# Mixture-of-experts layer rewritten from dense per-expert evaluation to sorted slots, with scatter and gather through DRAM

A Trainium2 kernel in Tile, reviewed for correctness before it was run.

## The reference

~~~python
import numpy as np
import jax
import jax.numpy as jnp
def _softmax(x, axis=-1):
    return jax.nn.softmax(x, axis=axis)
def _gelu(x):
    return jax.nn.gelu(x, approximate=True)
def _silu(x):
    return jax.nn.silu(x)
def _sigmoid(x):
    return jax.nn.sigmoid(x)
def _layernorm(x, axis=-1, eps=1e-05):
    m = jnp.mean(x, axis=axis, keepdims=True)
    v = jnp.var(x, axis=axis, keepdims=True)
    return (x - m) / jnp.sqrt(v + eps)
def _scatter_add(tgt, idx, src, axis=0):
    return tgt.at[idx].add(src)
def _segment_sum(src, seg, n):
    return jax.ops.segment_sum(src, seg, n)
kernel_name = 'mk_prb_d1_jaxref_r4_178328'
def setup_inputs(seed: int=0):
    np.random.seed(seed)
    _w = jnp.asarray
    def _L0_attn_setup():
        import jax, jax.numpy as jnp
        import numpy as np
        B, T, C = (64, 64, 256)
        N_HEAD, HEAD_SIZE, KV_RANK = (16, 64, 128)
        BLOCK_SIZE = 64
        key = jax.random.key(seed)
        ks = jax.random.split(key, 5)
        HD = N_HEAD * HEAD_SIZE
        def init(k, shape):
            fan_in = shape[0]
            bound = 1.0 / np.sqrt(fan_in)
            return jax.random.uniform(k, shape, jnp.float32, -bound, bound)
        return {'x': jax.random.normal(ks[0], (B, T, C), jnp.float32), 'w_kv_down': init(ks[1], (C, KV_RANK)), 'w_kv_up': init(ks[2], (KV_RANK, 2 * HD)), 'w_q': init(ks[3], (C, HD)), 'w_out': init(ks[4], (HD, C))}
    _L0_attn_in = _L0_attn_setup()
    def _L0_ffn_setup():
        import jax, jax.numpy as jnp
        import numpy as np
        H = 256
        I = 128
        E = 8
        K = 2
        SI = I * 2
        B, S = (2, 256)
        def _mlp(x, gw, uw, dw):
            return jax.nn.silu(x @ gw.T) * (x @ uw.T) @ dw.T
        key = jax.random.key(seed)
        ks = jax.random.split(key, 9)
        s = 0.02
        return {'x': jax.random.normal(ks[0], (B, S, H), jnp.float32), 'gate_w': jax.random.normal(ks[1], (E, H), jnp.float32) * s, 'lb_bias': jnp.zeros((E,), jnp.float32), 'expert_gate_w': jax.random.normal(ks[2], (E, I, H), jnp.float32) * s, 'expert_up_w': jax.random.normal(ks[3], (E, I, H), jnp.float32) * s, 'expert_down_w': jax.random.normal(ks[4], (E, H, I), jnp.float32) * s, 'shared_gate_w': jax.random.normal(ks[5], (SI, H), jnp.float32) * s, 'shared_up_w': jax.random.normal(ks[6], (SI, H), jnp.float32) * s, 'shared_down_w': jax.random.normal(ks[7], (H, SI), jnp.float32) * s}
    _L0_ffn_in = _L0_ffn_setup()
    _d = {'L0_attn_x': _L0_attn_in['x'], 'L0_attn_w_kv_down': _L0_attn_in['w_kv_down'], 'L0_attn_w_kv_up': _L0_attn_in['w_kv_up'], 'L0_attn_w_q': _L0_attn_in['w_q'], 'L0_attn_w_out': _L0_attn_in['w_out'], 'L0_ffn_gate_w': _L0_ffn_in['gate_w'], 'L0_ffn_lb_bias': _L0_ffn_in['lb_bias'], 'L0_ffn_expert_gate_w': _L0_ffn_in['expert_gate_w'], 'L0_ffn_expert_up_w': _L0_ffn_in['expert_up_w'], 'L0_ffn_expert_down_w': _L0_ffn_in['expert_down_w'], 'L0_ffn_shared_gate_w': _L0_ffn_in['shared_gate_w'], 'L0_ffn_shared_up_w': _L0_ffn_in['shared_up_w'], 'L0_ffn_shared_down_w': _L0_ffn_in['shared_down_w']}
    _x0 = _d['L0_attn_x']
    _d['L0_attn_x'] = jax.random.normal(jax.random.fold_in(jax.random.key(seed), 1), (8, 512, 256), dtype=_x0.dtype)
    del _x0
    return _d
def reference(L0_attn_x, L0_attn_w_kv_down, L0_attn_w_kv_up, L0_attn_w_q, L0_attn_w_out, L0_ffn_gate_w, L0_ffn_lb_bias, L0_ffn_expert_gate_w, L0_ffn_expert_up_w, L0_ffn_expert_down_w, L0_ffn_shared_gate_w, L0_ffn_shared_up_w, L0_ffn_shared_down_w):
    def _L0_attn_ref(x, w_kv_down, w_kv_up, w_q, w_out):
        import jax, jax.numpy as jnp
        import numpy as np
        B, T, C = (64, 64, 256)
        N_HEAD, HEAD_SIZE, KV_RANK = (16, 64, 128)
        BLOCK_SIZE = 64
        Bx, Tx, Cx = x.shape
        HD = N_HEAD * HEAD_SIZE
        latent_kv = x @ w_kv_down
        kv = latent_kv @ w_kv_up
        k, v = (kv[..., :HD], kv[..., HD:])
        k = k.reshape(Bx, Tx, N_HEAD, HEAD_SIZE)
        v = v.reshape(Bx, Tx, N_HEAD, HEAD_SIZE)
        q = (x @ w_q).reshape(Bx, Tx, N_HEAD, HEAD_SIZE)
        scale = HEAD_SIZE ** (-0.5)
        att = jnp.einsum('bqhd,bkhd->bhqk', q, k) * scale
        causal = jnp.tril(jnp.ones((Tx, Tx), dtype=bool))
        att = jnp.where(causal, att, -jnp.inf)
        att = jax.nn.softmax(att, axis=-1)
        y = jnp.einsum('bhqk,bkhd->bqhd', att, v)
        y = y.reshape(Bx, Tx, HD)
        return y @ w_out
    def _L0_ffn_ref(x, gate_w, lb_bias, expert_gate_w, expert_up_w, expert_down_w, shared_gate_w, shared_up_w, shared_down_w):
        import jax, jax.numpy as jnp
        import numpy as np
        H = 256
        I = 128
        E = 8
        K = 2
        SI = I * 2
        B, S = (2, 256)
        def _mlp(x, gw, uw, dw):
            return jax.nn.silu(x @ gw.T) * (x @ uw.T) @ dw.T
        b, s, h = x.shape
        xf = x.reshape(-1, h)
        logits = xf @ gate_w.T + lb_bias
        scores = jax.nn.sigmoid(logits.astype(jnp.float32))
        topw, topi = jax.lax.top_k(scores, K)
        topw = (topw / (topw.sum(-1, keepdims=True) + 1e-08)).astype(x.dtype)
        out = jnp.zeros_like(xf)
        for e in range(E):
            m = topi == e
            sel = m.any(axis=-1)
            cnt = m.sum()
            wmean = (topw * m).sum() / jnp.maximum(cnt, 1).astype(topw.dtype)
            y = _mlp(xf, expert_gate_w[e], expert_up_w[e], expert_down_w[e])
            out = out + jnp.where(sel[:, None], y * wmean, jnp.zeros((), x.dtype))
        out = out.reshape(b, s, h)
        out = out + _mlp(x, shared_gate_w, shared_up_w, shared_down_w)
        return out
    x = L0_attn_x
    xn = _layernorm(x, axis=-1)
    x = x + _L0_attn_ref(xn, L0_attn_w_kv_down, L0_attn_w_kv_up, L0_attn_w_q, L0_attn_w_out) + _L0_ffn_ref(xn, L0_ffn_gate_w, L0_ffn_lb_bias, L0_ffn_expert_gate_w, L0_ffn_expert_up_w, L0_ffn_expert_down_w, L0_ffn_shared_gate_w, L0_ffn_shared_up_w, L0_ffn_shared_down_w)
    return x
_drawn_inputs = setup_inputs
def setup_inputs(seed=0):
    import zlib
    import numpy as np
    out = dict(_drawn_inputs(seed))
    spreads = {'L0_ffn_lb_bias': (0.0, 0.8)}
    factors = {'L0_attn_w_q': 32.606,
     'L0_ffn_gate_w': 7.838,
     'L0_ffn_expert_gate_w': 6.781,
     'L0_ffn_expert_up_w': 6.696,
     'L0_ffn_expert_down_w': 6.707,
     'L0_ffn_shared_gate_w': 3.38,
     'L0_ffn_shared_up_w': 3.345,
     'L0_ffn_shared_down_w': 3.349,
     'L0_attn_w_kv_down': 4.183,
     'L0_attn_w_kv_up': 3.732,
     'L0_attn_w_out': 3.748}
    for name, (base, spread) in spreads.items():
        noise = np.random.default_rng([zlib.crc32(name.encode()), seed]).standard_normal(out[name].shape)
        drawn = base * np.exp(spread * noise) if base else spread * noise
        out[name] = jnp.asarray(drawn.astype(out[name].dtype))
    for name, factor in factors.items():
        out[name] = (out[name] * factor).astype(out[name].dtype)
    return out
~~~

## The kernel before

This version passed the check below.

~~~python
from contextlib import ExitStack
import concourse.bass as bass
import concourse.tile as tile
from concourse import mybir
from concourse.bass import ds, ts
from concourse.masks import make_identity
from concourse._compat import with_exitstack
F32 = mybir.dt.float32
AF = mybir.ActivationFunctionType
ALU = mybir.AluOpType
AX = mybir.AxisListType
PSUM = bass.MemoryType.PSUM
DRAM = bass.MemoryType.DRAM
P = 128
MASKED = 1.0e30
NO_MIN = 3.0e38
@with_exitstack
def kernel_body(
    ctx: ExitStack,
    tc: tile.TileContext,
    x: bass.AP,
    w_kv_down: bass.AP,
    w_kv_up: bass.AP,
    w_q: bass.AP,
    w_out: bass.AP,
    gate_w: bass.AP,
    lb_bias: bass.AP,
    eg_w: bass.AP,
    eu_w: bass.AP,
    ed_w: bass.AP,
    sg_w: bass.AP,
    su_w: bass.AP,
    sd_w: bass.AP,
    out: bass.AP,
):
    nc = tc.nc
    B, T, C = x.shape
    NCC = C // P
    R = w_kv_down.shape[1]
    HD = w_q.shape[1]
    D = 64
    H = HD // D
    NPAIR = H // 2
    E = gate_w.shape[2]
    I = eg_w.shape[3]
    NS = sd_w.shape[1]
    NT = B * T
    NTILE = NT // P
    NQ = T // P
    VH = 8
    assert R == P and I == P and C == 256 and T == 512
    QSCALE = -(float(D) ** -0.5)
    HN = NTILE // 2
    const = ctx.enter_context(tc.tile_pool(name="const", bufs=1))
    attw = ctx.enter_context(tc.tile_pool(name="attw", bufs=1))
    big = ctx.enter_context(tc.tile_pool(name="big", bufs=1))
    rt = ctx.enter_context(tc.tile_pool(name="rt", bufs=1))
    dram = ctx.enter_context(tc.tile_pool(name="dram", bufs=1, space=DRAM))
    vp = ctx.enter_context(tc.tile_pool(name="vp", bufs=2))
    qkp = ctx.enter_context(tc.tile_pool(name="qkp", bufs=2))
    small = ctx.enter_context(tc.tile_pool(name="small", bufs=4))
    ps_big = ctx.enter_context(tc.tile_pool(name="ps_big", bufs=2, space=PSUM))
    ps_pt = ctx.enter_context(tc.tile_pool(name="ps_pt", bufs=2, space=PSUM))
    ps_mm = ctx.enter_context(tc.tile_pool(name="ps_mm", bufs=2, space=PSUM))
    xf = x.rearrange("b t c -> (b t) c")
    outf = out.rearrange("b t c -> (b t) c")
    xs = big.tile([P, NTILE, C], F32, name="xs")
    xnT = big.tile([P, NCC, NT], F32, name="xnT")
    LB = NTILE // 8
    for k in range(8):
        nc.sync.dma_start(
            xs[:, ts(k, LB), :],
            xf[ts(k, LB * P), :].rearrange("(n p) c -> p n c", p=P),
        )
    gate_sb = const.tile([P, NCC, E], F32, name="gate_sb")
    nc.scalar.dma_start(gate_sb, gate_w)
    lb_sb = const.tile([P, E], F32, name="lb_sb")
    nc.scalar.dma_start(lb_sb, lb_bias.broadcast_to([P, E]))
    ident = const.tile([P, P], F32, name="ident")
    make_identity(nc, ident)
    ones = const.tile([P, P], F32, name="ones")
    nc.gpsimd.memset(ones, 1.0)
    mask = const.tile([P, T], F32, name="mask")
    nc.gpsimd.memset(mask, 0.0)
    nc.gpsimd.affine_select(
        out=mask[:, T - P :],
        in_=mask[:, T - P :],
        compare_op=ALU.is_ge,
        fill=MASKED,
        base=0,
        pattern=[[-1, P]],
        channel_multiplier=1,
    )
    rank = const.tile([P, E], F32, name="rank")
    for e in range(E):
        nc.gpsimd.memset(rank[:, e : e + 1], float(E - e))
    ffn = ExitStack()
    ffw = ffn.enter_context(tc.tile_pool(name="ffw", bufs=1))
    hp = ffn.enter_context(tc.tile_pool(name="hp", bufs=12))
    sgp = ffn.enter_context(tc.tile_pool(name="sgp", bufs=2))
    ln = ffn.enter_context(ExitStack())
    lnp = ln.enter_context(tc.tile_pool(name="lnp", bufs=3))
    sg_sb = ffw.tile([P, NCC, NS * P], F32, name="sg_sb")
    nc.scalar.dma_start(sg_sb, sg_w)
    su_sb = ffw.tile([P, NCC, NS * P], F32, name="su_sb")
    nc.scalar.dma_start(su_sb, su_w)
    eg_sb = ffw.tile([P, NCC, E, I], F32, name="eg_sb")
    nc.scalar.dma_start(eg_sb, eg_w)
    eu_sb = ffw.tile([P, NCC, E, I], F32, name="eu_sb")
    nc.scalar.dma_start(eu_sb, eu_w)
    ed_sb = ffw.tile([P, E, C], F32, name="ed_sb")
    nc.scalar.dma_start(ed_sb, ed_w)
    sd_sb = ffw.tile([P, NS, C], F32, name="sd_sb")
    nc.scalar.dma_start(sd_sb, sd_w)
    wkd_sb = attw.tile([P, NCC, R], F32, name="wkd_sb")
    nc.sync.dma_start(wkd_sb, w_kv_down.rearrange("(c p) r -> p c r", p=P))
    wkv_sb = attw.tile([P, 2 * HD], F32, name="wkv_sb")
    nc.sync.dma_start(wkv_sb, w_kv_up)
    wq_sb = attw.tile([P, NCC, HD], F32, name="wq_sb")
    nc.sync.dma_start(wq_sb, w_q.rearrange("(c p) m -> p c m", p=P))
    wo_sb = attw.tile([P, NPAIR, C], F32, name="wo_sb")
    nc.sync.dma_start(wo_sb, w_out.rearrange("(k p) c -> p k c", p=P))
    ps_lg = ps_pt.tile([P, NTILE, E], F32, tag="pt", name="ps_lg")
    for k in range(8):
        mv = lnp.tile([P, LB, 2], F32, name="mv")
        for j in range(LB):
            st = lnp.tile([P, 6], F32, name="st")
            nc.vector.bn_stats(st, xs[:, k * LB + j, :])
            nc.vector.bn_aggr(mv[:, j, :], st)
        ve = lnp.tile([P, LB], F32, name="ve")
        nc.vector.tensor_scalar_add(ve, mv[:, :, 1], 1e-5)
        sd = lnp.tile([P, LB], F32, name="sd")
        nc.scalar.activation(sd, ve, AF.Sqrt)
        r0 = lnp.tile([P, LB], F32, name="r0")
        nc.vector.reciprocal(r0, sd)
        r2 = lnp.tile([P, LB], F32, name="r2")
        nc.vector.tensor_mul(r2, r0, r0)
        nc.vector.tensor_mul(r2, r2, ve)
        nc.vector.tensor_scalar(r2, r2, -0.5, 1.5, ALU.mult, ALU.add)
        rstd = lnp.tile([P, LB], F32, name="rstd")
        nc.vector.tensor_mul(rstd, r0, r2)
        for j2 in range(LB // 2):
            n0 = k * LB + 2 * j2
            ps_t = ps_mm.tile([P, NCC, 2 * P], F32, tag="mm", name="ps_t")
            for u in range(2):
                j = 2 * j2 + u
                xn = lnp.tile([P, C], F32, name="xn")
                nc.vector.tensor_scalar(
                    xn, xs[:, n0 + u, :], mv[:, j, 0:1], rstd[:, j : j + 1],
                    ALU.subtract, ALU.mult,
                )
                for cc in range(NCC):
                    nc.tensor.transpose(ps_t[:, cc, ts(u, P)], xn[:, ts(cc, P)], ident)
            nc.scalar.copy(xnT[:, :, ds(n0 * P, 2 * P)], ps_t)
            for u in range(2):
                n = n0 + u
                for cc in range(NCC):
                    nc.tensor.matmul(
                        ps_lg[:, n, :], xnT[:, cc, ts(n, P)], gate_sb[:, cc, :],
                        start=(cc == 0), stop=(cc == NCC - 1),
                    )
    ln.close()
    cbp = ffn.enter_context(tc.tile_pool(name="cbp", bufs=3))
    def bc_e(a):
        return a.unsqueeze(1).broadcast_to([P, NTILE, E])
    def bc_n(a):
        return a.unsqueeze(2).broadcast_to([P, NTILE, E])
    sc = rt.tile([P, NTILE, E], F32, name="sc")
    nc.vector.tensor_tensor(sc, ps_lg, bc_e(lb_sb), ALU.add)
    nc.scalar.activation(sc, sc, AF.Sigmoid)
    tmp = rt.tile([P, NTILE, E], F32, name="tmp")
    top, sel = [], []
    for k in range(2):
        m = rt.tile([P, NTILE], F32, name=f"top{k}")
        nc.vector.tensor_reduce(m, sc, AX.X, ALU.max)
        nc.vector.tensor_tensor(tmp, sc, bc_n(m), ALU.is_equal)
        nc.vector.tensor_tensor(tmp, tmp, bc_e(rank), ALU.mult)
        key = rt.tile([P, NTILE], F32, name=f"key{k}")
        nc.vector.tensor_reduce(key, tmp, AX.X, ALU.max)
        s = rt.tile([P, NTILE, E], F32, name=f"sel{k}")
        nc.vector.tensor_tensor(s, tmp, bc_n(key), ALU.is_equal)
        if k == 0:
            nc.vector.scalar_tensor_tensor(sc, s, -4.0, sc, ALU.mult, ALU.add)
        top.append(m)
        sel.append(s)
    wsum = rt.tile([P, NTILE], F32, name="wsum")
    nc.vector.tensor_tensor(wsum, top[0], top[1], ALU.add)
    nc.vector.tensor_scalar_add(wsum, wsum, 1e-8)
    nc.vector.reciprocal(wsum, wsum)
    for k in range(2):
        nc.vector.tensor_tensor(top[k], top[k], wsum, ALU.mult)
    stat = rt.tile([P, 2 * E], F32, name="stat")
    nc.vector.tensor_tensor(sc, sel[0], bc_n(top[0]), ALU.mult)
    nc.vector.tensor_tensor(tmp, sel[1], bc_n(top[1]), ALU.mult)
    nc.vector.tensor_tensor(sc, sc, tmp, ALU.add)
    nc.vector.tensor_tensor(sel[0], sel[0], sel[1], ALU.add)
    nc.vector.tensor_reduce(stat[:, 0:E], sc.rearrange("p n e -> p e n"), AX.X, ALU.add)
    nc.vector.tensor_reduce(stat[:, E:], sel[0].rearrange("p n e -> p e n"), AX.X, ALU.add)
    ps_st = ps_mm.tile([P, 2 * E], F32, tag="mm", name="ps_st")
    nc.tensor.matmul(ps_st, ones, stat, start=True, stop=True)
    cnt = rt.tile([P, E], F32, name="cnt")
    nc.vector.tensor_scalar_max(cnt, ps_st[:, E:], 1.0)
    nc.vector.reciprocal(cnt, cnt)
    wmean = rt.tile([P, E], F32, name="wmean")
    nc.vector.tensor_tensor(wmean, ps_st[:, 0:E], cnt, ALU.mult)
    coef = rt.tile([P, 2, E, HN], F32, name="coef")
    for h in range(2):
        nc.vector.tensor_tensor(
            coef[:, h],
            sel[0][:, ts(h, HN), :].rearrange("p n e -> p e n"),
            wmean.unsqueeze(2).broadcast_to([P, E, HN]),
            ALU.mult,
        )
    ps_c = ps_mm.tile([P, 2, P], F32, tag="mm", name="ps_c")
    for h in range(2):
        nc.tensor.transpose(ps_c[:, h, :], coef[:, h].rearrange("p e n -> p (e n)"), ident)
    coefT = rt.tile([P, 2, P], F32, name="coefT")
    nc.vector.tensor_copy(coefT, ps_c)
    coef_d = dram.tile([2, E, HN * P], F32, name="coef_d")
    for h in range(2):
        nc.sync.dma_start(
            coef_d[h].rearrange("e (n t) -> (e n) t", t=P), coefT[:, h, :]
        )
    def ffn_down(b, hs):
        for tt in range(NQ):
            n = b * NQ + tt
            ps_d = ps_pt.tile([P, C], F32, tag="pt", name="ps_d")
            for u, h in enumerate(hs):
                w = sd_sb[:, u, :] if u < NS else ed_sb[:, u - NS, :]
                nc.tensor.matmul(
                    ps_d, h[:, ts(tt, P)], w, start=(u == 0), stop=(u == len(hs) - 1)
                )
            nc.vector.tensor_tensor(xs[:, n, :], ps_d, xs[:, n, :], ALU.add)
    pending = None
    for b in range(B):
        hs = []
        for u in range(NS + E):
            e = u - NS
            ps_gu = ps_big.tile([P, 2, T], F32, tag="big", name="ps_gu")
            for v, (ws, we) in enumerate(((sg_sb, eg_sb), (su_sb, eu_sb))):
                for cc in range(NCC):
                    nc.tensor.matmul(
                        ps_gu[:, v, :],
                        ws[:, cc, ts(u, P)] if e < 0 else we[:, cc, e, :],
                        xnT[:, cc, ts(b, T)],
                        start=(cc == 0), stop=(cc == NCC - 1),
                    )
            sg = sgp.tile([P, T], F32, name="sg")
            nc.scalar.activation(sg, ps_gu[:, 0, :], AF.Silu)
            if e >= 0:
                cb = cbp.tile([P, T], F32, name="cb")
                row = coef_d[b * NQ // HN, e : e + 1, ds((b * NQ) % HN * P, T)]
                nc.sync.dma_start(cb, row.broadcast_to([P, T]))
                nc.gpsimd.tensor_tensor(sg, sg, cb, ALU.mult)
            h = hp.tile([P, T], F32, name="h")
            nc.vector.tensor_tensor(h, ps_gu[:, 1, :], sg, ALU.mult)
            hs.append(h)
            if u == 1 and pending is not None:
                ffn_down(*pending)
        pending = (b, hs)
    ffn_down(*pending)
    ffn.close()
    ptp = ctx.enter_context(tc.tile_pool(name="ptp", bufs=4))
    pp = ctx.enter_context(tc.tile_pool(name="pp", bufs=4))
    sump = ctx.enter_context(tc.tile_pool(name="sump", bufs=3))
    rbp = ctx.enter_context(tc.tile_pool(name="rbp", bufs=3))
    rowp = ctx.enter_context(tc.tile_pool(name="rowp", bufs=4, space=DRAM))
    ytp = ctx.enter_context(tc.tile_pool(name="ytp", bufs=NPAIR + 3))
    op = ctx.enter_context(tc.tile_pool(name="op", bufs=3))
    lats, qks, vs, pts, rss, rbs = {}, {}, {}, {}, {}, {}
    yTs: dict = {}
    def latent(b):
        ps = ps_mm.tile([P, T], F32, tag="mm", name="ps_lat")
        for cc in range(NCC):
            nc.tensor.matmul(
                ps, wkd_sb[:, cc, :], xnT[:, cc, ts(b, T)],
                start=(cc == 0), stop=(cc == NCC - 1),
            )
        lat = qkp.tile([P, T], F32, name="lat")
        nc.scalar.copy(lat, ps)
        lats[b] = lat
    def values(b, g):
        v = vp.tile([P, NQ, VH * D], F32, name="v")
        for j in range(NQ):
            ps = ps_mm.tile([P, VH * D], F32, tag="mm", name="ps_v")
            nc.tensor.matmul(
                ps,
                lats[b][:, ts(j, P)],
                wkv_sb[:, ds(HD + g * VH * D, VH * D)],
                start=True, stop=True,
            )
            nc.any.tensor_copy(v[:, j, :], ps)
        vs[b, g] = v
    def queries_keys(b, p):
        ps = ps_mm.tile([P, T], F32, tag="mm", name="ps_q")
        for cc in range(NCC):
            nc.tensor.matmul(
                ps, wq_sb[:, cc, ts(p, P)], xnT[:, cc, ts(b, T)],
                start=(cc == 0), stop=(cc == NCC - 1),
            )
        q = qkp.tile([P, T], F32, name="q")
        nc.vector.tensor_scalar_mul(q, ps, QSCALE)
        ps = ps_mm.tile([P, T], F32, tag="mm", name="ps_k")
        nc.tensor.matmul(ps, wkv_sb[:, ts(p, P)], lats[b], start=True, stop=True)
        k = qkp.tile([P, T], F32, name="k")
        nc.scalar.copy(k, ps)
        qks[b, p] = (q, k)
    def scores(b, p, i):
        q, k = qks[b, p]
        n = (i + 1) * P
        ps = ps_big.tile([P, 2, T], F32, tag="big", name="ps_s")
        for j in range(2):
            nc.tensor.matmul(
                ps[:, j, :n], q[ts(j, D), ts(i, P)], k[ts(j, D), :n],
                start=True, stop=True,
            )
        pr = pp.tile([P, 2, T], F32, name="pr")
        if i == 0:
            rss[b, p] = sump.tile([P, 2, NQ], F32, name="rs")
        rs = rss[b, p]
        for j in range(2):
            mn = small.tile([P, 1], F32, name="mn")
            nc.vector.tensor_tensor_reduce(
                out=ps[:, j, :n], in0=ps[:, j, :n], in1=mask[:, T - n :],
                scale=1.0, scalar=NO_MIN, op0=ALU.add, op1=ALU.min, accum_out=mn,
            )
            nc.scalar.activation(
                pr[:, j, :n], ps[:, j, :n], AF.Exp, bias=mn, scale=-1.0,
                accum_out=rs[:, j, i : i + 1],
            )
        if i == NQ - 1:
            inverse_sums(b, p, rs)
        return pr
    def inverse_sums(b, p, rs):
        ri = sump.tile([P, 2, NQ], F32, name="ri")
        nc.vector.reciprocal(ri, rs)
        row = rowp.tile([2, T], F32, name="row")
        nc.sync.dma_start(row.rearrange("j (i q) -> q j i", q=P), ri)
        rb = rbp.tile([P, T], F32, name="rb")
        for j in range(2):
            nc.sync.dma_start(rb[ts(j, D), :], row[j : j + 1, :].broadcast_to([D, T]))
        rbs[b, p] = rb
    def transposed(b, p, i, pr):
        n = (i + 1) * P
        if i == 0:
            pts[b, p] = [ptp.tile([P, NQ, T], F32, name="pt") for _ in range(2)]
        for j in range(2):
            ps = ps_pt.tile([P, T], F32, tag="pt", name="ps_pt")
            for c in range(i + 1):
                nc.tensor.transpose(ps[:, ts(c, P)], pr[:, j, ts(c, P)], ident)
            to = pts[b, p][j][:, : i + 1, ts(i, P)]
            of = ps[:, :n].rearrange("p (c q) -> p c q", q=P)
            if j == 0:
                nc.vector.tensor_copy(to, of)
            else:
                nc.scalar.copy(to, of)
    def weighted(b, p):
        ps = ps_mm.tile([P, T], F32, tag="mm", name="ps_y")
        for c in range(NQ):
            for j in range(2):
                h = 2 * p + j
                nc.tensor.matmul(
                    ps[ts(j, D), c * P :],
                    vs[b, h // VH][:, c, ts(h % VH, D)],
                    pts[b, p][j][:, c, c * P :],
                    start=(c == 0), stop=(c == NQ - 1),
                )
        yT = ytp.tile([P, T], F32, name="yT")
        nc.scalar.copy(yT, ps)
        nc.gpsimd.tensor_tensor(yT, yT, rbs[b, p], ALU.mult)
        yTs[b, p] = yT
    def project(b):
        for tt in range(NQ):
            n = b * NQ + tt
            ps = ps_mm.tile([P, C], F32, tag="mm", name="ps_o")
            for p in range(NPAIR):
                nc.tensor.matmul(
                    ps, yTs[b, p][:, ts(tt, P)], wo_sb[:, p, :],
                    start=(p == 0), stop=(p == NPAIR - 1),
                )
            o = op.tile([P, C], F32, name="o")
            nc.vector.tensor_tensor(o, ps, xs[:, n, :], ALU.add)
            nc.sync.dma_start(outf[ts(n, P), :], o)
    units = [(b, p, i) for b in range(B) for p in range(NPAIR) for i in range(NQ)]
    PG = VH // 2
    latent(0)
    values(0, 0)
    queries_keys(0, 0)
    LAG = 2
    probs: list = []
    PLAG = 2
    for t in range(len(units) + LAG + 1 + PLAG):
        if t < len(units):
            b, p, i = units[t]
            probs.append((b, p, i, scores(b, p, i)))
        if LAG < t <= len(units) + LAG and units[t - LAG - 1][2] == NQ - 1:
            weighted(*units[t - LAG - 1][:2])
        last = t - LAG - 1 - PLAG
        if last >= 0 and units[last][1:] == (NPAIR - 1, NQ - 1):
            project(units[last][0])
        if LAG <= t < len(units) + LAG:
            transposed(*probs.pop(0))
        if t + NQ < len(units):
            b1, p1, _ = units[t + NQ]
            if i == 0 and p1 == 0:
                latent(b1)
            if i == 1:
                queries_keys(b1, p1)
            if i == 2 and p1 % PG == 0:
                values(b1, p1 // PG)
def kernel(**inputs):
    import numpy as np
    import concourse.bacc as bacc
    from concourse.bass_utils import run_bass_kernel_spmd as run
    def chunked(w):
        w = np.moveaxis(np.asarray(w), -1, 0)
        return np.moveaxis(w.reshape(w.shape[0] // P, P, *w.shape[1:]), 0, 1)
    a = {k: np.asarray(v) for k, v in inputs.items()}
    arrays = {
        "x": a["L0_attn_x"],
        "w_kv_down": a["L0_attn_w_kv_down"],
        "w_kv_up": a["L0_attn_w_kv_up"],
        "w_q": a["L0_attn_w_q"],
        "w_out": a["L0_attn_w_out"],
        "gate_w": chunked(a["L0_ffn_gate_w"]),
        "lb_bias": a["L0_ffn_lb_bias"].reshape(1, -1),
        "eg_w": chunked(a["L0_ffn_expert_gate_w"]),
        "eu_w": chunked(a["L0_ffn_expert_up_w"]),
        "ed_w": np.transpose(a["L0_ffn_expert_down_w"], (2, 0, 1)),
        "sg_w": chunked(a["L0_ffn_shared_gate_w"]),
        "su_w": chunked(a["L0_ffn_shared_up_w"]),
        "sd_w": chunked(a["L0_ffn_shared_down_w"]),
    }
    nc = bacc.Bacc("TRN2", target_bir_lowering=False, num_devices=1)
    in_map, args = {}, []
    for name, arr in arrays.items():
        arr = np.ascontiguousarray(arr)
        in_map[f"in_{name}_dram"] = arr
        args.append(
            nc.dram_tensor(
                f"in_{name}_dram", arr.shape, mybir.dt.from_np(arr.dtype), kind="ExternalInput"
            ).ap()
        )
    shape = a["L0_attn_x"].shape
    args.append(nc.dram_tensor("out_0_dram", shape, F32, kind="ExternalOutput").ap())
    with tile.TileContext(nc) as tc:
        kernel_body(tc, *args)
    r = run(nc, [in_map], core_ids=[0])
    return r.results[0]["out_0_dram"]
~~~

## The change

The change stops running all eight experts over every token. It gives each (token, chosen expert) pair a slot in an expert-sorted list padded to 256-row tiles, scatters the normalised rows into that list in DRAM, and runs each of the 39 tiles with the weights of its own expert, gathered by row index. The results go back to DRAM and are gathered per token, scaled by the expert's mean weight and added to the residual. The shared expert stays dense, and expert FLOPs fall to about a third.

~~~diff
--- before.py
+++ after.py
@@ -5,16 +5,19 @@
 from concourse.bass import ds, ts
 from concourse.masks import make_identity
 from concourse._compat import with_exitstack
 F32 = mybir.dt.float32
+I32 = mybir.dt.int32
 AF = mybir.ActivationFunctionType
 ALU = mybir.AluOpType
 AX = mybir.AxisListType
 PSUM = bass.MemoryType.PSUM
 DRAM = bass.MemoryType.DRAM
 P = 128
 MASKED = 1.0e30
 NO_MIN = 3.0e38
+TOPK = 2
+SLOTS = 256
 @with_exitstack
 def kernel_body(
     ctx: ExitStack,
     tc: tile.TileContext,
@@ -49,9 +52,10 @@
     NQ = T // P
     VH = 8
     assert R == P and I == P and C == 256 and T == 512
     QSCALE = -(float(D) ** -0.5)
-    HN = NTILE // 2
+    NET = NT * TOPK // SLOTS + E - 1
+    NU = SLOTS // P
     const = ctx.enter_context(tc.tile_pool(name="const", bufs=1))
     attw = ctx.enter_context(tc.tile_pool(name="attw", bufs=1))
     big = ctx.enter_context(tc.tile_pool(name="big", bufs=1))
     rt = ctx.enter_context(tc.tile_pool(name="rt", bufs=1))
@@ -93,26 +97,46 @@
     )
     rank = const.tile([P, E], F32, name="rank")
     for e in range(E):
         nc.gpsimd.memset(rank[:, e : e + 1], float(E - e))
+    below = const.tile([P, P], F32, name="below")
+    nc.gpsimd.memset(below, 1.0)
+    nc.gpsimd.affine_select(
+        out=below, in_=below, compare_op=ALU.is_ge, fill=0.0, base=-1,
+        pattern=[[1, P]], channel_multiplier=-1,
+    )
+    count = const.tile([P, P], F32, name="count")
+    nc.gpsimd.iota(count, [[1, P]], base=0, channel_multiplier=0,
+                   allow_small_or_imprecise_dtypes=True)
+    here = const.tile([P, 1], F32, name="here")
+    nc.gpsimd.iota(here, [[1, 1]], base=0, channel_multiplier=1,
+                   allow_small_or_imprecise_dtypes=True)
     ffn = ExitStack()
     ffw = ffn.enter_context(tc.tile_pool(name="ffw", bufs=1))
-    hp = ffn.enter_context(tc.tile_pool(name="hp", bufs=12))
+    hp = ffn.enter_context(tc.tile_pool(name="hp", bufs=4))
+    ep = ffn.enter_context(tc.tile_pool(name="ep", bufs=3))
+    ep2 = ffn.enter_context(tc.tile_pool(name="ep2", bufs=2))
     sgp = ffn.enter_context(tc.tile_pool(name="sgp", bufs=2))
     ln = ffn.enter_context(ExitStack())
     lnp = ln.enter_context(tc.tile_pool(name="lnp", bufs=3))
     sg_sb = ffw.tile([P, NCC, NS * P], F32, name="sg_sb")
     nc.scalar.dma_start(sg_sb, sg_w)
     su_sb = ffw.tile([P, NCC, NS * P], F32, name="su_sb")
     nc.scalar.dma_start(su_sb, su_w)
-    eg_sb = ffw.tile([P, NCC, E, I], F32, name="eg_sb")
-    nc.scalar.dma_start(eg_sb, eg_w)
-    eu_sb = ffw.tile([P, NCC, E, I], F32, name="eu_sb")
-    nc.scalar.dma_start(eu_sb, eu_w)
-    ed_sb = ffw.tile([P, E, C], F32, name="ed_sb")
-    nc.scalar.dma_start(ed_sb, ed_w)
     sd_sb = ffw.tile([P, NS, C], F32, name="sd_sb")
     nc.scalar.dma_start(sd_sb, sd_w)
+    WG, WU, WD, WR = 0, NCC * I, 2 * NCC * I, 2 * NCC * I + C
+    wall_d = dram.tile([E * P, WR], F32, name="wall_d")
+    for e in range(E):
+        for at, w in ((WG, eg_w), (WU, eu_w)):
+            nc.scalar.dma_start(
+                wall_d[ts(e, P), ds(at, NCC * I)].rearrange("p (c i) -> p c i", i=I),
+                w[:, :, e, :],
+            )
+        nc.scalar.dma_start(wall_d[ts(e, P), ds(WD, C)], ed_w[:, e, :])
+    xn_all = ffw.tile([P, NTILE, C], F32, name="xn_all")
+    xg_d = dram.tile([NET * SLOTS, C], F32, name="xg_d")
+    yg_d = dram.tile([NET * SLOTS, C], F32, name="yg_d")
     wkd_sb = attw.tile([P, NCC, R], F32, name="wkd_sb")
     nc.sync.dma_start(wkd_sb, w_kv_down.rearrange("(c p) r -> p c r", p=P))
     wkv_sb = attw.tile([P, 2 * HD], F32, name="wkv_sb")
     nc.sync.dma_start(wkv_sb, w_kv_up)
@@ -143,9 +167,9 @@
             n0 = k * LB + 2 * j2
             ps_t = ps_mm.tile([P, NCC, 2 * P], F32, tag="mm", name="ps_t")
             for u in range(2):
                 j = 2 * j2 + u
-                xn = lnp.tile([P, C], F32, name="xn")
+                xn = xn_all[:, n0 + u, :]
                 nc.vector.tensor_scalar(
                     xn, xs[:, n0 + u, :], mv[:, j, 0:1], rstd[:, j : j + 1],
                     ALU.subtract, ALU.mult,
                 )
@@ -159,9 +183,8 @@
                         ps_lg[:, n, :], xnT[:, cc, ts(n, P)], gate_sb[:, cc, :],
                         start=(cc == 0), stop=(cc == NCC - 1),
                     )
     ln.close()
-    cbp = ffn.enter_context(tc.tile_pool(name="cbp", bufs=3))
     def bc_e(a):
         return a.unsqueeze(1).broadcast_to([P, NTILE, E])
     def bc_n(a):
         return a.unsqueeze(2).broadcast_to([P, NTILE, E])
@@ -189,78 +212,179 @@
     nc.vector.reciprocal(wsum, wsum)
     for k in range(2):
         nc.vector.tensor_tensor(top[k], top[k], wsum, ALU.mult)
     stat = rt.tile([P, 2 * E], F32, name="stat")
+    both = rt.tile([P, NTILE, E], F32, name="both")
+    nc.vector.tensor_tensor(both, sel[0], sel[1], ALU.add)
     nc.vector.tensor_tensor(sc, sel[0], bc_n(top[0]), ALU.mult)
     nc.vector.tensor_tensor(tmp, sel[1], bc_n(top[1]), ALU.mult)
     nc.vector.tensor_tensor(sc, sc, tmp, ALU.add)
-    nc.vector.tensor_tensor(sel[0], sel[0], sel[1], ALU.add)
     nc.vector.tensor_reduce(stat[:, 0:E], sc.rearrange("p n e -> p e n"), AX.X, ALU.add)
-    nc.vector.tensor_reduce(stat[:, E:], sel[0].rearrange("p n e -> p e n"), AX.X, ALU.add)
+    nc.vector.tensor_reduce(stat[:, E:], both.rearrange("p n e -> p e n"), AX.X, ALU.add)
+    flat = both.rearrange("p n e -> p (n e)")
+    ps_tot = ps_mm.tile([P, NTILE, E], F32, tag="mm", name="ps_tot")
+    nc.tensor.matmul(ps_tot.rearrange("p n e -> p (n e)"), ones, flat, start=True, stop=True)
     ps_st = ps_mm.tile([P, 2 * E], F32, tag="mm", name="ps_st")
     nc.tensor.matmul(ps_st, ones, stat, start=True, stop=True)
+    tot = rt.tile([P, E, NTILE], F32, name="tot")
+    nc.vector.tensor_copy(tot, ps_tot.rearrange("p n e -> p e n"))
+    ps_pre = ps_mm.tile([P, NTILE, E], F32, tag="mm", name="ps_pre")
+    nc.tensor.matmul(ps_pre.rearrange("p n e -> p (n e)"), below, flat, start=True, stop=True)
     cnt = rt.tile([P, E], F32, name="cnt")
-    nc.vector.tensor_scalar_max(cnt, ps_st[:, E:], 1.0)
-    nc.vector.reciprocal(cnt, cnt)
+    nc.vector.tensor_copy(cnt, ps_st[:, E:])
+    rcnt = rt.tile([P, E], F32, name="rcnt")
+    nc.vector.tensor_scalar_max(rcnt, cnt, 1.0)
+    nc.vector.reciprocal(rcnt, rcnt)
     wmean = rt.tile([P, E], F32, name="wmean")
-    nc.vector.tensor_tensor(wmean, ps_st[:, 0:E], cnt, ALU.mult)
-    coef = rt.tile([P, 2, E, HN], F32, name="coef")
-    for h in range(2):
-        nc.vector.tensor_tensor(
-            coef[:, h],
-            sel[0][:, ts(h, HN), :].rearrange("p n e -> p e n"),
-            wmean.unsqueeze(2).broadcast_to([P, E, HN]),
-            ALU.mult,
+    nc.vector.tensor_tensor(wmean, ps_st[:, 0:E], rcnt, ALU.mult)
+    M = NT // SLOTS
+    need = rt.tile([P, E, M], F32, name="need")
+    step = rt.tile([P, M], F32, name="step")
+    nc.vector.tensor_scalar_mul(step, count[:, :M], float(SLOTS))
+    nc.vector.tensor_tensor(
+        need, cnt.unsqueeze(2).broadcast_to([P, E, M]),
+        step.unsqueeze(1).broadcast_to([P, E, M]), ALU.is_gt,
+    )
+    tiles = rt.tile([P, E], F32, name="tiles")
+    nc.vector.tensor_reduce(tiles, need, AX.X, ALU.add)
+    end = rt.tile([P, E], F32, name="end")
+    nc.vector.tensor_tensor_scan(end, ones[:, :E], tiles, 0.0, ALU.mult, ALU.add)
+    upto = rt.tile([P, E, NTILE], F32, name="upto")
+    for e in range(E):
+        nc.vector.tensor_tensor_scan(
+            upto[:, e, :], ones[:, :NTILE], tot[:, e, :], 0.0, ALU.mult, ALU.add
         )
-    ps_c = ps_mm.tile([P, 2, P], F32, tag="mm", name="ps_c")
-    for h in range(2):
-        nc.tensor.transpose(ps_c[:, h, :], coef[:, h].rearrange("p e n -> p (e n)"), ident)
-    coefT = rt.tile([P, 2, P], F32, name="coefT")
-    nc.vector.tensor_copy(coefT, ps_c)
-    coef_d = dram.tile([2, E, HN * P], F32, name="coef_d")
-    for h in range(2):
-        nc.sync.dma_start(
-            coef_d[h].rearrange("e (n t) -> (e n) t", t=P), coefT[:, h, :]
-        )
-    def ffn_down(b, hs):
+    nc.vector.tensor_tensor(upto, upto, tot, ALU.subtract)
+    first_slot = rt.tile([P, E], F32, name="first_slot")
+    nc.vector.tensor_tensor(first_slot, end, tiles, ALU.subtract)
+    nc.vector.tensor_scalar_mul(first_slot, first_slot, float(SLOTS))
+    nc.vector.tensor_tensor(
+        upto, upto, first_slot.unsqueeze(2).broadcast_to([P, E, NTILE]), ALU.add
+    )
+    slot = rt.tile([P, NTILE, E], F32, name="slot")
+    nc.vector.tensor_tensor(slot, ps_pre, upto.rearrange("p e n -> p n e"), ALU.add)
+    at = rt.tile([P, TOPK, NTILE], F32, name="at")
+    for k in range(TOPK):
+        nc.vector.tensor_tensor(tmp, sel[k], slot, ALU.mult)
+        nc.vector.tensor_reduce(at[:, k, :], tmp, AX.X, ALU.add)
+    at_i = rt.tile([P, TOPK, NTILE], I32, name="at_i")
+    nc.vector.tensor_copy(at_i, at)
+    of_t = rt.tile([P, NET, E], F32, name="of_t")
+    nc.vector.tensor_tensor(
+        of_t, count[:, :NET].unsqueeze(2).broadcast_to([P, NET, E]),
+        end.unsqueeze(1).broadcast_to([P, NET, E]), ALU.is_ge,
+    )
+    wrow = rt.tile([P, NET], F32, name="wrow")
+    nc.vector.tensor_reduce(wrow, of_t, AX.X, ALU.add)
+    nc.vector.tensor_scalar(wrow, wrow, float(E - 1), float(P), ALU.min, ALU.mult)
+    nc.vector.tensor_scalar_add(wrow, wrow, here)
+    wrow_i = rt.tile([P, NET], I32, name="wrow_i")
+    nc.vector.tensor_copy(wrow_i, wrow)
+    coef = rt.tile([P, TOPK, NTILE], F32, name="coef")
+    for k in range(TOPK):
+        nc.vector.tensor_tensor(tmp, sel[k], bc_e(wmean), ALU.mult)
+        nc.vector.tensor_reduce(coef[:, k, :], tmp, AX.X, ALU.add)
+    for n in range(NTILE):
+        for k in range(TOPK):
+            ins = nc.gpsimd.indirect_dma_start(
+                out=xg_d[:, :],
+                out_offset=bass.IndirectOffsetOnAxis(ap=at_i[:, k, n : n + 1], axis=0),
+                in_=xn_all[:, n, :],
+                in_offset=None,
+            )
+            tc.declare_no_dep(ins.ins, group="scatter", reason="rows of different slots")
+            tc.add_to_no_dep_group("scatter", ins.ins)
+    def swiglu(ps, to, width):
+        sg = sgp.tile([P, T], F32, name="sg")
+        nc.scalar.activation(sg[:, :width], ps[:, 0, :], AF.Silu)
+        nc.vector.tensor_tensor(to, ps[:, 1, :], sg[:, :width], ALU.mult)
+    def shared_down(b, hs):
         for tt in range(NQ):
             n = b * NQ + tt
             ps_d = ps_pt.tile([P, C], F32, tag="pt", name="ps_d")
             for u, h in enumerate(hs):
-                w = sd_sb[:, u, :] if u < NS else ed_sb[:, u - NS, :]
                 nc.tensor.matmul(
-                    ps_d, h[:, ts(tt, P)], w, start=(u == 0), stop=(u == len(hs) - 1)
+                    ps_d, h[:, ts(tt, P)], sd_sb[:, u, :],
+                    start=(u == 0), stop=(u == NS - 1),
                 )
             nc.vector.tensor_tensor(xs[:, n, :], ps_d, xs[:, n, :], ALU.add)
     pending = None
     for b in range(B):
         hs = []
-        for u in range(NS + E):
-            e = u - NS
+        for u in range(NS):
             ps_gu = ps_big.tile([P, 2, T], F32, tag="big", name="ps_gu")
-            for v, (ws, we) in enumerate(((sg_sb, eg_sb), (su_sb, eu_sb))):
+            for v, w in enumerate((sg_sb, su_sb)):
                 for cc in range(NCC):
                     nc.tensor.matmul(
-                        ps_gu[:, v, :],
-                        ws[:, cc, ts(u, P)] if e < 0 else we[:, cc, e, :],
-                        xnT[:, cc, ts(b, T)],
+                        ps_gu[:, v, :], w[:, cc, ts(u, P)], xnT[:, cc, ts(b, T)],
                         start=(cc == 0), stop=(cc == NCC - 1),
                     )
-            sg = sgp.tile([P, T], F32, name="sg")
-            nc.scalar.activation(sg, ps_gu[:, 0, :], AF.Silu)
-            if e >= 0:
-                cb = cbp.tile([P, T], F32, name="cb")
-                row = coef_d[b * NQ // HN, e : e + 1, ds((b * NQ) % HN * P, T)]
-                nc.sync.dma_start(cb, row.broadcast_to([P, T]))
-                nc.gpsimd.tensor_tensor(sg, sg, cb, ALU.mult)
             h = hp.tile([P, T], F32, name="h")
-            nc.vector.tensor_tensor(h, ps_gu[:, 1, :], sg, ALU.mult)
+            swiglu(ps_gu, h, T)
             hs.append(h)
-            if u == 1 and pending is not None:
-                ffn_down(*pending)
+        if pending is not None:
+            shared_down(*pending)
         pending = (b, hs)
-    ffn_down(*pending)
+    shared_down(*pending)
+    def expert_rows(t):
+        w = ep.tile([P, WR], F32, name="w")
+        nc.gpsimd.indirect_dma_start(
+            out=w[:, :],
+            out_offset=None,
+            in_=wall_d[:, :],
+            in_offset=bass.IndirectOffsetOnAxis(ap=wrow_i[:, t : t + 1], axis=0),
+        )
+        xg = ep.tile([P, NU, C], F32, name="xg")
+        nc.sync.dma_start(xg, xg_d[ts(t, SLOTS), :].rearrange("(u p) c -> p u c", p=P))
+        ps = ps_mm.tile([P, NCC, SLOTS], F32, tag="mm", name="ps_x")
+        for u in range(NU):
+            for cc in range(NCC):
+                nc.tensor.transpose(ps[:, cc, ts(u, P)], xg[:, u, ts(cc, P)], ident)
+        xgT = ep.tile([P, NCC, SLOTS], F32, name="xgT")
+        nc.scalar.copy(xgT, ps)
+        return w, xgT
+    def expert_hidden(w, xgT):
+        ps = ps_big.tile([P, 2, SLOTS], F32, tag="big", name="ps_e")
+        for v, at in enumerate((WG, WU)):
+            for cc in range(NCC):
+                nc.tensor.matmul(
+                    ps[:, v, :], w[:, ds(at + cc * I, I)], xgT[:, cc, :],
+                    start=(cc == 0), stop=(cc == NCC - 1),
+                )
+        h = ep2.tile([P, SLOTS], F32, name="he")
+        swiglu(ps, h, SLOTS)
+        return h
+    def expert_down(t, w, h):
+        ps = ps_pt.tile([P, NU, C], F32, tag="pt", name="ps_ed")
+        for u in range(NU):
+            nc.tensor.matmul(
+                ps[:, u, :], h[:, ts(u, P)], w[:, ds(WD, C)], start=True, stop=True
+            )
+        y = ep2.tile([P, NU, C], F32, name="ye")
+        nc.vector.tensor_copy(y, ps)
+        nc.sync.dma_start(yg_d[ts(t, SLOTS), :].rearrange("(u p) c -> p u c", p=P), y)
+    rows, hidden = {}, {}
+    for t in range(NET + 2):
+        if t < NET:
+            rows[t] = expert_rows(t)
+        if 1 <= t <= NET:
+            hidden[t - 1] = expert_hidden(*rows[t - 1])
+        if t >= 2:
+            expert_down(t - 2, rows.pop(t - 2)[0], hidden.pop(t - 2))
     ffn.close()
+    cmb = ctx.enter_context(tc.tile_pool(name="cmb", bufs=4))
+    for n in range(NTILE):
+        for k in range(TOPK):
+            yg = cmb.tile([P, C], F32, name="yg")
+            nc.gpsimd.indirect_dma_start(
+                out=yg[:, :],
+                out_offset=None,
+                in_=yg_d[:, :],
+                in_offset=bass.IndirectOffsetOnAxis(ap=at_i[:, k, n : n + 1], axis=0),
+            )
+            nc.vector.scalar_tensor_tensor(
+                xs[:, n, :], yg, coef[:, k, n : n + 1], xs[:, n, :], ALU.mult, ALU.add
+            )
     ptp = ctx.enter_context(tc.tile_pool(name="ptp", bufs=4))
     pp = ctx.enter_context(tc.tile_pool(name="pp", bufs=4))
     sump = ctx.enter_context(tc.tile_pool(name="sump", bufs=3))
     rbp = ctx.enter_context(tc.tile_pool(name="rbp", bufs=3))
~~~

## The check

The check is the build for the chip, then a run in the instruction-level simulator with its race detector on. The run must end, and the outputs must be finite and agree with the reference within bounds. The ways it can end:

A. it passes
B. a data race: two accesses to the same memory (SBUF, PSUM or DRAM) that nothing orders, a PSUM bank conflict among them
C. a semaphore race: a wait that different increments can meet, or an increment or clear that is not ordered with a wait and can change what the wait sees
D. deadlock or hang: instructions wait on each other for ever, whether the build finds the cycle, the simulator stops, or the run times out
E. NaN or inf turns up in an output or on the way
F. wrong values: finite, but they differ from the reference by more than the check allows
G. a read of memory that was never written or still holds another tile's data, or an access out of bounds
H. the build refuses the kernel: no space, an operand or instruction that the hardware rules do not allow, or a check of the builder such as low-precision accumulation
I. the chip stops the program with an error

## The review, before the run

**SBUF budget (least trusted).** The Trainium skill's page "SBUF — State Buffer" gives 224 KiB per partition on trn2, about 208 KiB (212,992 bytes) after the DMA-descriptor scratch. In bytes per partition, with small tiles rounded to 32:

- Kept for the whole kernel, before: const 3,200, attw 25,600, big 65,536, rt 6,912, vp 16,384, qkp 12,288, small 128. Sum 130,048.
- Attention pools, unchanged: ptp 32,768, pp 16,384, sump 192, rbp 6,144, ytp 11 × 2,048 = 22,528, op 3,072. Sum 81,088.
- The old attention phase is therefore 211,136, or 206.2 KiB. It fitted with under 2 KiB spare.

The change adds to the permanent pools:

- const gains `below`, `count` and `here`: +1,056.
- rt loses the old `coef` and `coefT`. It gains `both`, `tot`, `upto`, `slot` (1,024 each), `of_t` (39·8·4 = 1,248), `need` (512) and small tiles. It reaches about 12,000: +5,088.
- `cmb = ctx.enter_context(tc.tile_pool(name="cmb", bufs=4))` is entered on `ctx`, so its 4,096 stays open through attention.

The new attention phase is 211,136 + 1,056 + 5,088 + 4,096 = 221,376 bytes, or 216.2 KiB. That is about 8 KiB over.

The FFN phase is also over. The permanent pools are now 136,192. ffw is 38,912 (`xn_all` alone is 32,768), hp 8,192, ep 3 × 7,168 = 21,504, ep2 6,144 and sgp 4,096. That is 215,040, or 210 KiB, and lnp adds about 700 while open. Dropping the resident expert weights saved 24 KiB and shrinking `hp` saved 16 KiB. `xn_all`, `ep` and `ep2` take more than that back. No pool closes earlier to compensate: vp and qkp are open during the FFN although unused there.

**Padding rows of `xg_d`.** NET = 32 + 7 = 39 tiles, so 9,984 rows, and the scatters write exactly 8,192. `nc.sync.dma_start(xg, xg_d[ts(t, SLOTS), :]...)` reads all 39 tiles. 1,792 rows are read without ever being written, and nothing clears `xg_d`. These would be NaN in the simulator. With a pass-through transpose they stay in their own token columns and are never gathered. With a multiply by `ident`, or any check on intermediates, they would surface. This is a second real fault if the build gets that far.

**Scatter ordering.** The 64 scatters name all of `xg_d[:, :]` and are excused from each other by the "scatter" group. Real rows are unique, since `sel[k]` is one-hot and slots are exclusive prefixes. The loads of `xg` must wait for all 64, not only the last. This depends on how the group is kept, a modest race risk.

**Checked and found safe.**
- `below` keeps 1 where m − p − 1 ≥ 0, so `ps_pre` is the exclusive prefix over partitions. `upto` minus `tot` is the exclusive prefix over tiles.
- Sum of ceil(c/256) is at most floor((8192 + 8·255)/256) = 39, so no slot is out of range. All integers are exact in fp32.
- `wrow` is clamped to expert 7, so weight gathers stay inside `wall_d`.
- `sel[0]` is no longer overwritten, and `both` feeds the counts. `coef` matches the reference's `wmean` per selected expert.
- PSUM: ps_big takes 4 banks, ps_pt 2, ps_mm 2, total 8. `ps_e`, `ps_x` and `ps_ed` are each one 2 KiB bank. The two groups in `ps_e` run one after the other, so the second start flag costs the first nothing. Tile orders readers of a bank after its matmuls.
- `ps_pre` reuses the slot of `ps_tot` only after the copy to `tot`, and `ps_st` is read from its own slot. No cycle.
- Ring depths: `rows` holds at most three sets against ep's 3; `hidden` holds two against ep2's 2; `hs` plus `pending` hold four against hp's 4.
- `yg_d` is written in all 39 tiles before the gathers read it.

The least trust belongs to the pool sizes: both phases exceed the budget, and this is settled at build time.

A 5%, B 3%, C 1%, D 1%, E 9%, F 1%, G 5%, H 74%, I 1%

Forecast: H

## The result

The version was refused by the build.

~~~text
ValueError: Not enough space for pool "sgp" with 4 kb per partition, max_allocated=0 in MemoryType.SB. There was 1.84375 kb per partition left
  Pool allocated at kernel.py:118
  line 571, in kernel: kernel_body(tc, *args)
~~~

## The repair

A later version passed the same check. Against the failing version:

~~~diff
--- before.py
+++ after.py
@@ -58,7 +58,7 @@
     const = ctx.enter_context(tc.tile_pool(name="const", bufs=1))
     attw = ctx.enter_context(tc.tile_pool(name="attw", bufs=1))
     big = ctx.enter_context(tc.tile_pool(name="big", bufs=1))
-    rt = ctx.enter_context(tc.tile_pool(name="rt", bufs=1))
+    keep = ctx.enter_context(tc.tile_pool(name="keep", bufs=1))
     dram = ctx.enter_context(tc.tile_pool(name="dram", bufs=1, space=DRAM))
     vp = ctx.enter_context(tc.tile_pool(name="vp", bufs=2))
     qkp = ctx.enter_context(tc.tile_pool(name="qkp", bufs=2))
@@ -111,10 +111,10 @@
     nc.gpsimd.iota(here, [[1, 1]], base=0, channel_multiplier=1,
                    allow_small_or_imprecise_dtypes=True)
     ffn = ExitStack()
+    rt = ffn.enter_context(tc.tile_pool(name="rt", bufs=1))
     ffw = ffn.enter_context(tc.tile_pool(name="ffw", bufs=1))
     hp = ffn.enter_context(tc.tile_pool(name="hp", bufs=4))
     ep = ffn.enter_context(tc.tile_pool(name="ep", bufs=3))
-    ep2 = ffn.enter_context(tc.tile_pool(name="ep2", bufs=2))
     sgp = ffn.enter_context(tc.tile_pool(name="sgp", bufs=2))
     ln = ffn.enter_context(ExitStack())
     lnp = ln.enter_context(tc.tile_pool(name="lnp", bufs=3))
@@ -136,6 +136,14 @@
     xn_all = ffw.tile([P, NTILE, C], F32, name="xn_all")
     xg_d = dram.tile([NET * SLOTS, C], F32, name="xg_d")
     yg_d = dram.tile([NET * SLOTS, C], F32, name="yg_d")
+    zero = ffw.tile([P, C], F32, name="zero")
+    nc.gpsimd.memset(zero, 0.0)
+    NZ = NET * NU // 6
+    for k in range(6):
+        nc.gpsimd.dma_start(
+            xg_d[ts(k, NZ * P), :].rearrange("(n p) c -> p n c", p=P),
+            zero.unsqueeze(1).broadcast_to([P, NZ, C]),
+        )
     wkd_sb = attw.tile([P, NCC, R], F32, name="wkd_sb")
     nc.sync.dma_start(wkd_sb, w_kv_down.rearrange("(c p) r -> p c r", p=P))
     wkv_sb = attw.tile([P, 2 * HD], F32, name="wkv_sb")
@@ -266,7 +274,7 @@
     for k in range(TOPK):
         nc.vector.tensor_tensor(tmp, sel[k], slot, ALU.mult)
         nc.vector.tensor_reduce(at[:, k, :], tmp, AX.X, ALU.add)
-    at_i = rt.tile([P, TOPK, NTILE], I32, name="at_i")
+    at_i = keep.tile([P, TOPK, NTILE], I32, name="at_i")
     nc.vector.tensor_copy(at_i, at)
     of_t = rt.tile([P, NET, E], F32, name="of_t")
     nc.vector.tensor_tensor(
@@ -279,7 +287,7 @@
     nc.vector.tensor_scalar_add(wrow, wrow, here)
     wrow_i = rt.tile([P, NET], I32, name="wrow_i")
     nc.vector.tensor_copy(wrow_i, wrow)
-    coef = rt.tile([P, TOPK, NTILE], F32, name="coef")
+    coef = keep.tile([P, TOPK, NTILE], F32, name="coef")
     for k in range(TOPK):
         nc.vector.tensor_tensor(tmp, sel[k], bc_e(wmean), ALU.mult)
         nc.vector.tensor_reduce(coef[:, k, :], tmp, AX.X, ALU.add)
@@ -318,7 +326,7 @@
                         ps_gu[:, v, :], w[:, cc, ts(u, P)], xnT[:, cc, ts(b, T)],
                         start=(cc == 0), stop=(cc == NCC - 1),
                     )
-            h = hp.tile([P, T], F32, name="h")
+            h = hp.tile([P, T], F32, tag="h", name="h")
             swiglu(ps_gu, h, T)
             hs.append(h)
         if pending is not None:
@@ -350,7 +358,7 @@
                     ps[:, v, :], w[:, ds(at + cc * I, I)], xgT[:, cc, :],
                     start=(cc == 0), stop=(cc == NCC - 1),
                 )
-        h = ep2.tile([P, SLOTS], F32, name="he")
+        h = hp.tile([P, SLOTS], F32, tag="h", name="he")
         swiglu(ps, h, SLOTS)
         return h
     def expert_down(t, w, h):
@@ -359,7 +367,7 @@
             nc.tensor.matmul(
                 ps[:, u, :], h[:, ts(u, P)], w[:, ds(WD, C)], start=True, stop=True
             )
-        y = ep2.tile([P, NU, C], F32, name="ye")
+        y = hp.tile([P, NU, C], F32, tag="h", name="ye")
         nc.vector.tensor_copy(y, ps)
         nc.sync.dma_start(yg_d[ts(t, SLOTS), :].rearrange("(u p) c -> p u c", p=P), y)
     rows, hidden = {}, {}
~~~

## Which parts matter

Each of these was run through the same check:

- only the part of the repair at lines 139 to 139 (from `wkd_sb = attw.tile([P, NCC, R], F32, name="wkd_sb")`) of the failing version: was refused by the build, as before
- only the part of the repair at lines 321 to 321 (from `h = hp.tile([P, T], F32, name="h")`) of the failing version: was refused by the build, as before
- only the part of the repair at lines 353 to 362 (from `h = ep2.tile([P, SLOTS], F32, name="he")`) of the failing version: was refused by the build ("ValueError: Not enough space for pool "ytp" with 22 kb per partition, max_allocated=0 in MemoryType.SB. There was 16.65625 kb per partition left /   Pool allocated at kernel.py:392 /   line 571, in kernel: kernel_body(tc, *args)")
- the repair without its part at lines 139 to 139 (from `wkd_sb = attw.tile([P, NCC, R], F32, name="wkd_sb")`) of the failing version: produced NaN or inf ("NonfiniteError: xg_d_179 has 22272 nan elements, 33.984375%")
- the repair without its part at lines 269 to 282 (from `at_i = rt.tile([P, TOPK, NTILE], I32, name="at_i")`) of the failing version: deadlocked ("DeadlockException: Deadlock detected! / Tile ps_pt_2681 (needed by I-2682, InstMatmult from kernel.py::482) is waiting for a slot of tag 'pt' of pool 'ps_pt' (bufs=2); all of that tag's slots are held by ps_pt_2658, ps_pt_2661. / Tile pr_2713 (needed by I-2716, InstActivation from kernel.py::459) is waiting for a slot of tag 'pr' (without tag= or offset=, a tile's tag is its name) of pool 'pp' (bufs=4); all of that tag's slots are held by pr_2630, pr_2649, pr_2667, pr_2692.")
- the repair without its part at lines 321 to 321 (from `h = hp.tile([P, T], F32, name="h")`) of the failing version: passed the check

## Why

**Fault.** The pools open at the same time ask for more SBUF per partition than the build has. `sgp` is only the pool that no longer fits; its line is unchanged.

**Arithmetic at `sgp`, in bytes per partition, small tiles rounded up to 32.**
- Open for the whole kernel: const 4,256, attw 25,600, big 65,536, rt 12,000, vp 16,384, qkp 12,288, small 128. Sum 136,192.
- Opened on `ffn` before `sgp`: ffw 38,912 (`xn_all` alone 32,768), hp 8,192, ep 21,504, ep2 6,144.
- Together 210,944, exactly 206 KiB.

The message leaves 1.84375 KiB, or 1,888 bytes, so the limit works out at 212,832. `sgp` needs 2 × 2,048 = 4,096 and is 2,208 short.

Before the change the same point, `sgp` included, stood at 189,440; after it, 215,040. The 25,600 difference is const +1,056, rt +5,088, ffw +8,192, ep +21,504, ep2 +6,144, less 16,384 from `hp`.

**A second overflow, in attention.** The run with only lines 353 to 362 shows it. `he` and `ye` move into `hp`, so `ep2` is empty and `sgp` fits. The build then stops at `ytp`. The 136,192 plus cmb 4,096, ptp 32,768, pp 16,384, sump 192 and rbp 6,144 make 195,776. That leaves 17,056 bytes, the 16.65625 KiB printed, against 22,528 needed. `op` would need 3,072 more.

**What cures it.** The repair makes two independent savings, one for each phase.
- `he` and `ye` take tag `"h"` of `hp`. Its slots are already 2,048 bytes and its count stays four, so 6,144 bytes disappear from the FFN phase. The empty `ep2` line can stay or go: in the single-part run it was still there and `sgp` passed.
- `rt` is opened on `ffn` and closes with it. That does not shrink the FFN phase, but frees 11,488 bytes for attention. The phase becomes 124,704 + 4,096 + 81,088 = 209,888, under 212,832. This move has no run of its own; arithmetic supports it.

`at_i` and `coef` are read by the combine loop after `ffn.close()`, so with the `rt` move they have to live in a pool still open there, here `keep`. Without that part the repair deadlocks. The code order there is scores into `pr`, transposes into `ps_pt`, copies into `pt`. The printed waiters are a later `ps_pt` tile behind two earlier ones and a later `pr` tile behind four earlier ones. What keeps the holders from finishing is not printed. A likely root is that pools opened after `ffn.close()` lie over `rt` while its tiles still have readers; no run isolates it.

These are cures: the memory demand really falls.

**A second fault behind the first.** The scatters write 8,192 of the 9,984 rows of `xg_d`, and nothing cleared the other 1,792. The repair without the zero fill stops with `xg_d_179 has 22272 nan elements, 33.984375%`. That is 22,272 of 65,536, one 256 × 256 tile with 87 unwritten rows. The fill writes 6 × 13 × 128 = 9,984 rows. It has nothing to do with the refusal, as its single-part run shows: refused as before.

**No part in it.** The explicit tag at line 321: the repair passes without it, since the tile already had the tag `h` by name.

**Not settled.** How much smaller a repair could be, such as smaller `ep` depth or closing `cmb` early (not run).

## On a chip

The refusal comes before anything reaches a chip, but it guards a real limit: the skill's SBUF page gives about 208 KiB usable per partition on trn2 once the DMA-descriptor scratch is taken off, and these phases ask for 210 and 216.2 KiB. The unwritten `xg_d` rows would hold whatever DRAM held; by the code their results are never gathered, but no run shown tells what a chip would do with them.

## The review in hindsight

The forecast was right, and the deciding step was adding up every pool open at once, in two phases. The FFN sum of 215,040 less `sgp` is 210,944, which with the 1,888 bytes the message leaves gives a limit of 212,832. The later `ytp` message gives the same limit: the attention sum of 221,376 less `ytp` and `op` is 195,776, and 17,056 were left.

The review used 212,992 bytes as the limit, while the messages work out at 212,832; the 160 bytes change nothing here. It presented the attention phase first and did not say which pool the build would name, although the FFN pools are opened earlier in the code.

The unwritten padding rows were named with the right count of 1,792 and the right consequence, NaN, as a fault waiting behind the build; the run without the zero fill confirms the NaN, and the count follows from the code. The scatter group was left as a modest race risk. The repaired version passed with those lines unchanged, so it was not a fault under this check.

## What to carry to other kernels

When a change adds working buffers, sum all the pools open together for each phase, since a pool entered on the outer stack counts in every later phase. Start from the spare room of the old version, here under 2 KiB in attention, and expect a second overflow behind the first. When a pool is moved to a shorter scope, find every tile read after its close and keep it elsewhere. A buffer padded to whole tiles needs its padding written before whole tiles are read.
